# A change to a kernel

A Trainium2 kernel in raw Bass. Each change is traced through the code before it is run; then its result is given, and at the end why.

## The inputs

From the reference program:

~~~python
kernel_name = 'mk_early_fusion_d1_tok_img1024_r4_64d3b9'
~~~

The reference program's inputs, by name, type and shape:

~~~text
x: float32 [8, 512, 256, 4]
txt: float32 [8, 77, 256]
L0_tok_weight: float32 [256, 4]
L0_tok_weighted_sum: float32 [256, 256]
L0_attn_in_proj_weight: float32 [768, 256]
L0_attn_in_proj_bias: float32 [768]
L0_attn_logit_scale: float32 [16, 1, 1]
L0_attn_head_scale: float32 [16, 1, 1]
L0_attn_out_w: float32 [256, 256]
L0_attn_out_b: float32 [256]
L0_ffn_gamma1: float32 [256]
L0_ffn_Wq: float32 [256, 256]
L0_ffn_bq: float32 [256]
L0_ffn_Wdown: float32 [256, 64]
L0_ffn_bdown: float32 [64]
L0_ffn_Wup: float32 [64, 512]
L0_ffn_bup: float32 [512]
L0_ffn_Wo: float32 [256, 256]
L0_ffn_bo: float32 [256]
L0_ffn_gamma2: float32 [256]
L0_ffn_Wg: float32 [256, 8]
L0_ffn_bg: float32 [8]
L0_ffn_We: float32 [8, 256, 256]
~~~

## The kernel

This version passes the check below. Parts that the changes do not touch are left out, as marked.

~~~python
import concourse.bass as bass
from concourse import mybir
from contextlib import ExitStack
F32 = mybir.dt.float32
BF16 = mybir.dt.bfloat16
F16 = mybir.dt.float16
U32 = mybir.dt.uint32
I32 = mybir.dt.int32
ALU = mybir.AluOpType
ACT = mybir.ActivationFunctionType
AX = mybir.AxisListType
P = 128
B = 8
N_IMG, N_TXT = 512, 77
D = 256
KC = D // P
H, HD = 16, 16
FX = D * 4
XC = FX // P
IMG_TILES = N_IMG * B // P
TOKENS = (N_IMG + N_TXT) * B
TILES = -(-TOKENS // P)
TAIL = TOKENS - (TILES - 1) * P
LAT = 64
E = 8
BIG = float(2 ** 120)
RSQRT_MAGIC = 0x5F3759DF
LN_EPS, RMS_EPS = 1e-5, 1e-6
MEAN, RS, NM, RR = range(4)
NR = MEAN
XB = 6
XT = 3
MIX = 4
HEAD = range(TILES - 2, TILES + 1)
AHEAD = 4
WS = 256.0
NBIAS = 3 * D + D + D + D + E
BC = -(-NBIAS // P)
def wait(eng, sem, value):
    if not isinstance(value, int) or value > 0:
        eng.wait_ge(sem, value)
def settle(eng, sem):
    eng.wait_ge(sem, 1)
def tiles_in_order(eng, body, back, ahead, unroll=2, last_ahead=None, start=None, then=None):
    first = -(-(back + 1) // unroll) * unroll
    turns = (TILES - (last_ahead or ahead) - first) // unroll
    for i in range(-ahead if start is None else start, first):
        body(i, i % unroll)
    with eng.Fori(first // unroll, first // unroll + turns) as g:
        for p in range(unroll):
            body(g * unroll + p, p)
    for i in range(first + unroll * turns, TILES + back):
        body(i, i % unroll)
        if then:
            then(i)
def in_tail(head, i):
    if i in HEAD:
        turn = i - HEAD[-1] - 1
        head(turn, turn % 2)
def real(i, k):
    return not isinstance(i, int) or 0 <= i + k < TILES
def build(nc, x, txt, wst_in, w_rep, in_w, logit, head, out_w, g1, wq, wd, bd, wu, bu, bv, bo, bq, bg,
          wo, g2, wg, we, biases, bscale_c, ident_c, amask_c, fmask_c, out):
    with ExitStack() as ctx, ExitStack() as phase1:
        def sb(name, shape, dt=F32, stack=ctx):
            return stack.enter_context(nc.sbuf_tensor(name, shape, dt))
        def halves(name, shape):
            return sb(name + "_h", shape, F16), sb(name + "_l", shape, F16)
        def sem(name):
            return ctx.enter_context(nc.semaphore(name))
# ... lines 71 to 109 left out
        v48 = [sb(f"v48_{p}", [P, 16, 48]) for p in range(2)]
        def sb1(name, shape, dt=F32):
            return sb(name, shape, dt, phase1)
        def halves1(name, shape):
            return sb1(name + "_h", shape, F16), sb1(name + "_l", shape, F16)
        wst = sb1("wst", [P, 2, D])
        wrep = sb1("wrep", [P, 4, D])
        tokw = sb1("tokw", [P, XC, D])
        tokw_h, tokw_l = halves1("tokw", [P, XC, D])
# ... lines 119 to 125 left out
        bu_s = sb1("bu_s", [P, 2 * D])
        bu_h, bu_l = halves1("bu", [P, 2 * D])
        wo_s = sb1("wo_s", [P, KC, D])
        wg_s = sb1("wg_s", [P, KC, E])
        we_s = sb1("we_s", [P, KC, E, D])
        g1_s = sb1("g1_s", [P, KC])
        g2_s = sb1("g2_s", [P, KC])
        gain = {n: sb1(f"gain_{n}", [P, KC]) for n in ("head", "one", "g1", "g2")}
        bias_f = sb1("bias_f", [P, BC])
        bias_s = sb1("bias_s", [P, BC])
        bias_l = [sb1(f"bias_l{k}", [P, BC]) for k in range(3)]
        bias_p = [sb1(f"bias_p{k}", [P, BC], BF16) for k in range(3)]
        am_f = sb1("am_f", [4, P + 512])
        fm_f = sb1("fm_f", [2, P + 512])
        xbuf = [sb1(f"xbuf{b}", [P, XC, P]) for b in range(XB)]
        x_t = [halves1(f"x_t{b}", [P, XC, P]) for b in range(XT)]
        st1 = sb1("st1", [P, TILES, 6])
        warm = sb1("warm", [P, 1])
        bv_s = sb1("bv_s", [P, KC])
        bank = [ctx.enter_context(nc.psum_tensor(f"bank{n}", [P, 512], F32)) for n in range(8)]
        def product(dst, a_h, a_l, b_h, b_l, chunks, start=True, stop=True):
            for c in range(chunks):
                nc.tensor.matmul(dst, a_h(c), b_h(c), start=start and c == 0, stop=False)
                nc.tensor.matmul(dst, a_h(c), b_l(c), start=False, stop=False)
                last = nc.tensor.matmul(dst, a_l(c), b_h(c), start=False, stop=stop and c == chunks - 1)
            return last
        def rows_times(dst, t_h, t_l, w_h, w_l, bias=None):
            last = product(dst, lambda c: t_h[:, c, :], lambda c: t_l[:, c, :], w_h, w_l, KC, stop=bias is None)
            if bias is not None:
                last = nc.tensor.matmul(dst, ones3[:, :], brow[:, bias], start=False, stop=True)
            return last
        wa_in, wf_in, we_in, b_in, tokw_in, c_in, txt_in, txt_zero = (
            sem(n) for n in ("wa_in", "wf_in", "we_in", "b_in", "tokw_in", "c_in", "txt_in", "txt_zero"))
        x_in = [sem(f"x_in{b}") for b in range(XB)]
        tokw_f, tokw_hi, tokw_ready = sem("tokw_f"), sem("tokw_hi"), sem("tokw_ready")
        ls_min, bv_ready = sem("ls_min"), sem("bv_ready")
        parts_ready, brow_in, bu_ready = sem("parts_ready"), sem("brow_in"), sem("bu_ready")
        consts_ready, link1, gains_ready, w_hi = sem("consts_ready"), sem("link1"), sem("gains_ready"), sem("w_hi")
        hi_ready, lo_ready = sem("hi_ready"), sem("lo_ready")
        mix_done, h_ready, st_ready, cf_ready = (sem(n) for n in ("mix_done", "h_ready", "st_ready", "cf_ready"))
        veps_ready, rs_ready, st_txt, cf_txt, nm_ready = (sem(n) for n in ("veps_ready", "rs_ready", "st_txt", "cf_txt", "nm_ready"))
        txt_tiles = TILES - IMG_TILES
        early = IMG_TILES - 8
        lots = []
        def coefficients(pool, lo, hi):
            lots.append(lo)
            n = len(lots)
            if lo < IMG_TILES:
                pool.wait_ge(cf_ready, hi)
            else:
                pool.wait_ge(cf_txt, hi - IMG_TILES)
            mean, rs, nm = (cf_all[:, lo:hi, k:k + 1].squeeze(2) for k in (MEAN, RS, NM))
            nc.gpsimd.tensor_tensor(rs, rs, ln_eps[:, :].to_broadcast([P, hi - lo]), ALU.add)
            nc.gpsimd.tensor_scalar(nm, mean, -1.0, None, ALU.mult).then_inc(veps_ready, 1)
            pool.wait_ge(veps_ready, n)
            nc.gpsimd.tensor_tensor(rs, rs, neghalf[:, lo:hi], ALU.pow).then_inc(rs_ready, 1)
            pool.wait_ge(rs_ready, n)
            nc.gpsimd.tensor_tensor(nm, nm, rs, ALU.mult).then_inc(nm_ready, 1)
            pool.wait_ge(nm_ready, n)
        pieces = [(inw, inw_h, inw_l, "one", c, slice(384 * k, 384 * k + 384)) for c in range(KC) for k in range(2)]
        pieces += [(outw, outw_h, outw_l, "head", c, slice(0, D)) for c in range(KC)]
        attn_pieces = len(pieces)
        pieces += [(wq_s, wq_h, wq_l, "g1", c, slice(0, D)) for c in range(KC)]
        pieces += [(wd_s, wd_h, wd_l, "g1", c, slice(0, 2 * LAT)) for c in range(KC)]
        pieces += [(wo_s, wo_h, wo_l, "one", c, slice(0, D)) for c in range(KC)]
        pieces += [(wg_s, wg_h, wg_l, "g2", c, slice(0, E)) for c in range(KC)]
        ffn_pieces = len(pieces)
        pieces += [(we_s, we_h, we_l, "g2", c, slice(2 * k, 2 * k + 2)) for c in range(KC) for k in range(E // 2)]
        due = {10: range(0, 2), 11: range(2, 4), 12: range(4, 6), 15: range(6, 8), 16: range(8, 10), 17: range(10, 12),
               18: range(12, 14)}
        due |= {20 + k: range(14 + k, 15 + k) for k in range(len(pieces) - 14)}
        WU_AT, TXT_AT, BIAS_AT = 19, 5, 13
        with nc.Block() as block:
            @block.sync
            def _(sp):
                sp.dma_start(wst[:, :, :], wst_in).then_inc(tokw_in, 16)
                sp.dma_start(wrep[:, :, :], w_rep.unsqueeze(0).to_broadcast([P, 4 * D])).then_inc(tokw_in, 16)
                def tile(i):
                    if i >= XB:
                        sp.wait_ge(lo_ready, i - XB + 1)
                    sp.dma_start(xbuf[i % XB][:, :, :], x[i * P:(i + 1) * P, :]).then_inc(x_in[i % XB], 16)
                def load(sem_in, *items):
                    for dst, src in items:
                        sp.dma_start(dst, src).then_inc(sem_in, 16)
                for i in range(4):
                    tile(i)
                full = TILES - 1 - IMG_TILES
                sp.wait_ge(txt_zero, 1)
                load(txt_in, (h_all[:, IMG_TILES:TILES - 1, :], txt[0:full * P, :].rearrange("(n p) f -> p n f", p=P)),
                     (h_all[0:TAIL, TILES - 1, :], txt[full * P:full * P + TAIL, :]))
                for i in range(4, IMG_TILES):
                    tile(i)
                    if i == 5:
                        load(wa_in, (inw[:, :, :], in_w.rearrange("(c p) n -> p c n", p=P)),
                             (outw[:, :, :], out_w.rearrange("(c p) n -> p c n", p=P)), (headw[:, :], head))
                    if i == 7:
                        load(b_in, (bv_s[:, :], bv), (bo_s[:, :], bo.unsqueeze(0).to_broadcast([P, D])),
                             (bq_s[:, :], bq.unsqueeze(0).to_broadcast([P, D])),
                             (bg_s[:, :], bg.unsqueeze(0).to_broadcast([P, E])), (bias_f[:, :], biases),
                             (bias_s[:, :], bscale_c), (ls[:, :], logit.unsqueeze(0).to_broadcast([P, H])))
                    if i == 9:
                        load(wf_in, (wq_s[:, :, :], wq.rearrange("(c p) n -> p c n", p=P)),
                             (wd_s[:, :, :], wd.rearrange("(c p) n -> p c n", p=P)), (wu_s[0:LAT, :], wu), (wu_s[LAT:2 * LAT, :], wu),
                             (bu_s[LAT:LAT + 2, :], bu.unsqueeze(0).to_broadcast([2, 2 * D])), (g1_s[:, :], g1), (g2_s[:, :], g2))
                    if i == 10:
                        load(wf_in, (wo_s[:, :, :], wo.rearrange("(c p) n -> p c n", p=P)),
                             (wg_s[:, :, :], wg.rearrange("(c p) n -> p c n", p=P)), (bd_s[0:LAT, :], bd.unsqueeze(1)), (bd_s[LAT:P, :], bd.unsqueeze(1)))
                    if i == 11:
                        load(c_in, (ident[:, :], ident_c), (am_f[:, :], amask_c), (fm_f[:, :], fmask_c))
                    if 12 <= i < 20 and i % 2 == 0:
                        c, k = (i - 12) // 4, (i - 12) // 2 % 2
                        load(we_in, (we_s[:, c, 4 * k:4 * k + 4, :],
                                     we[4 * k:4 * k + 4, c * P:(c + 1) * P, :].rearrange("e p f -> p e f")))
                sp.wait_ge(parts_ready, 3)
                for k in range(3):
                    sp.dma_start(brow[k:k + 1, :], bias_p[k][:, :]).then_inc(brow_in, 16)
                sp.wait_ge(bu_ready, 1)
                sp.dma_start(wu_b[LAT:LAT + 1, :], bu_h[LAT:LAT + 1, :]).then_inc(brow_in, 16)
                sp.dma_start(wu_b[LAT + 1:LAT + 2, :], bu_l[LAT:LAT + 1, :]).then_inc(brow_in, 16)
                sp.wait_ge(brow_in, 16 * 5)
            @block.scalar
            def _(act):
                act.wait_ge(consts_ready, 1)
                nc.scalar.activation(warm[:, :], ln_eps[:, :], ACT.Copy)
                def high(i):
                    act.wait_ge(x_in[i % XB], 16 * (i // XB + 1))
                    if i >= XT:
                        act.wait_ge(mix_done, i - XT + 1)
                    nc.scalar.activation(x_t[i % XT][0][:, :, :], xbuf[i % XB][:, :, :], ACT.Copy).then_inc(hi_ready, 1)
                def keep(i):
                    act.wait_ge(mix_done, i + 1)
                    nc.scalar.activation(h_all[:, i, :], bank[i % MIX][:, 0:D], ACT.Copy, scale=1.0 / WS).then_inc(h_ready, 1)
                def piece(n):
                    w, w_h, _, of, c, part = pieces[n]
                    if n == 0:
                        act.wait_ge(wa_in, 16 * 3)
                        act.wait_ge(gains_ready, 1)
                    if n == attn_pieces:
                        act.wait_ge(wf_in, 16 * 11)
                        act.wait_ge(gains_ready, 2)
                    if n == ffn_pieces:
                        act.wait_ge(we_in, 16 * 4)
                    nc.scalar.activation(w_h[:, c, part], w[:, c, part], ACT.Identity,
                                         scale=gain[of][:, c:c + 1]).then_inc(w_hi, 1)
                high(0)
                for d in range(4):
                    act.wait_ge(tokw_f, d + 1)
                    nc.scalar.activation(tokw_h[:, 2 * d:2 * d + 2, :], tokw[:, 2 * d:2 * d + 2, :], ACT.Copy).then_inc(tokw_hi, 1)
                for i in range(1, IMG_TILES):
                    high(i)
                    if i >= XT:
                        keep(i - XT)
                    for n in due.get(i, ()):
                        piece(n)
                    if i == WU_AT:
                        nc.scalar.activation(wu_c[0:LAT, :], wu_s[0:LAT, :], ACT.Copy)
                        nc.scalar.activation(wu_b[0:LAT, :], wu_s[0:LAT, :], ACT.Copy)
                        nc.scalar.activation(bu_h[LAT:LAT + 2, :], bu_s[LAT:LAT + 2, :], ACT.Copy)
                        nc.scalar.activation(wu_t[LAT:P, :], wu_s[LAT:P, :], ACT.Copy).then_inc(w_hi, 1)
                for i in range(IMG_TILES - XT, IMG_TILES):
                    keep(i)
            @block.gpsimd
            def _(pool):
                nc.gpsimd.memset(h_all[96:128, TILES - 1, :], 0.0).then_inc(txt_zero, 1)
                pool.wait_ge(txt_zero, 1)
                nc.gpsimd.memset(neghalf[:, :], -0.5)
                nc.gpsimd.memset(onehalf[:, :], 1.5)
                nc.gpsimd.memset(ln_eps[:, :], LN_EPS)
                nc.gpsimd.memset(rms_eps[:, :], RMS_EPS)
                nc.gpsimd.memset(rms_ws[:, :], RMS_EPS * WS * WS)
                nc.gpsimd.memset(gain["one"][:, :], WS)
                nc.gpsimd.memset(ones3[:, :], 1.0)
                nc.gpsimd.memset(kpad[:, :, :, :], 0.0)
                nc.gpsimd.memset(qpad[:, :, :], 0.0)
                for p in range(2):
                    nc.gpsimd.memset(vaug[p][:, :, HD:HD + 1], 1.0)
                for p in range(2):
                    nc.gpsimd.memset(v48[p][:, :, 33:48], 0.0)
                    last = nc.gpsimd.memset(v48[p][:, :, 32:33], 1.0)
                last.then_inc(consts_ready, 1)
                pool.wait_ge(consts_ready, 1)
                nc.gpsimd.memset(lat_l[LAT:LAT + 2, :], 1.0).then_inc(consts_ready, 1)
                pool.wait_ge(consts_ready, 2)
                coefficients(pool, IMG_TILES, TILES)
                pool.wait_ge(wa_in, 16 * 3)
                nc.gpsimd.tensor_scalar(gain["head"][:, :], headw[:, :], WS, None, ALU.mult).then_inc(gains_ready, 1)
                pool.wait_ge(b_in, 16 * 7)
                wide = bv_s[:, :].unsqueeze(2).to_broadcast([P, KC, P])
                nc.gpsimd.tensor_copy(bv_h[:, :, :], wide).then_inc(bv_ready, 1)
                pool.wait_ge(bv_ready, 1)
                nc.gpsimd.tensor_tensor(bv_l[:, :, :], wide, bv_h[:, :, :], ALU.subtract).then_inc(bv_ready, 1)
                pool.wait_ge(wf_in, 16 * 11)
                nc.gpsimd.tensor_scalar(gain["g1"][:, :], g1_s[:, :], WS, None, ALU.mult)
                nc.gpsimd.tensor_scalar(gain["g2"][:, :], g2_s[:, :], WS, None, ALU.mult).then_inc(gains_ready, 1)
                pool.wait_ge(c_in, 16 * 3)
                nc.gpsimd.tensor_copy(am[:, :], am_f[:, :])
                nc.gpsimd.tensor_copy(fm[:, :], fm_f[:, :]).then_inc(consts_ready, 1)
                for lo in range(0, early, 8):
                    coefficients(pool, lo, lo + 8)
            @block.vector
            def _(dve):
                def low(i):
                    dve.wait_ge(hi_ready, i + 1)
                    nc.vector.tensor_tensor(x_t[i % XT][1][:, :, :], xbuf[i % XB][:, :, :], x_t[i % XT][0][:, :, :],
                                            ALU.subtract).then_inc(lo_ready, 1)
                def weight(d):
                    if d == 0:
                        dve.wait_ge(tokw_in, 32)
                    nc.vector.scalar_tensor_tensor(out=tokw[:, 2 * d:2 * d + 2, :], in0=wst[:, :, :], scalar=WS,
                                                   in1=wrep[:, d, :].unsqueeze(1).to_broadcast([P, 2, D]),
                                                   op0=ALU.mult, op1=ALU.mult).then_inc(tokw_f, 1)
                def weight_low(d):
                    dve.wait_ge(tokw_hi, d + 1)
                    nc.vector.tensor_tensor(tokw_l[:, 2 * d:2 * d + 2, :], tokw[:, 2 * d:2 * d + 2, :],
                                            tokw_h[:, 2 * d:2 * d + 2, :], ALU.subtract).then_inc(tokw_ready, 1)
                def stats(i, n, taken, kept):
                    nc.vector.bn_stats(st1[:, i, :], h_all[:, i, :]).then_inc(taken, 1)
                    dve.wait_ge(taken, n)
                    nc.vector.bn_aggr(cf_all[:, i, 0:2], st1[:, i, :]).then_inc(kept, 1)
                def take(i):
                    dve.wait_ge(h_ready, i + 1)
                    stats(i, i + 1, st_ready, cf_ready)
                def text(n):
                    if n == 0:
                        dve.wait_ge(txt_in, 32)
                        dve.wait_ge(consts_ready, 2)
                    stats(IMG_TILES + n, n + 1, st_txt, cf_txt)
                def piece(n):
                    w, w_h, w_l, of, c, part = pieces[n]
                    dve.wait_ge(w_hi, n + 1 if n < 14 else n + 2)
                    nc.vector.scalar_tensor_tensor(out=w_l[:, c, part], in0=w[:, c, part], scalar=gain[of][:, c:c + 1],
                                                   in1=w_h[:, c, part], op0=ALU.mult, op1=ALU.subtract)
                def biases_split():
                    dve.wait_ge(b_in, 16 * 7)
                    n = 0
                    def linked(op):
                        nonlocal n
                        n += 1
                        op.then_inc(link1, 1)
                        dve.wait_ge(link1, n)
                    linked(nc.vector.tensor_tensor(bias_l[0][:, :], bias_f[:, :], bias_s[:, :], ALU.mult))
                    for k in range(3):
                        nc.vector.tensor_copy(bias_p[k][:, :], bias_l[k][:, :]).then_inc(parts_ready, 1)
                        dve.wait_ge(parts_ready, k + 1)
                        if k < 2:
                            linked(nc.vector.tensor_tensor(bias_l[k + 1][:, :], bias_l[k][:, :], bias_p[k][:, :], ALU.subtract))
                    nc.vector.tensor_scalar(ls[:, :], ls[:, :], 4.605170185988091, -20.0, ALU.min, ALU.max).then_inc(ls_min, 1)
                weight(0)
                weight(1)
                weight_low(0)
                low(0)
                weight(2)
                weight_low(1)
                weight(3)
                weight_low(2)
                weight_low(3)
                for i in range(1, IMG_TILES):
                    low(i)
                    if i >= XT:
                        take(i - XT)
                    if TXT_AT <= i < TXT_AT + txt_tiles:
                        text(i - TXT_AT)
                    if i == BIAS_AT:
                        biases_split()
                    for n in due.get(i, ()):
                        piece(n)
                    if i == WU_AT:
                        dve.wait_ge(w_hi, 15)
                        nc.vector.tensor_tensor(wu_c[LAT:P, :], wu_s[LAT:P, :], wu_t[LAT:P, :], ALU.subtract)
                        nc.vector.tensor_tensor(bu_l[LAT:LAT + 2, :], bu_s[LAT:LAT + 2, :], bu_h[LAT:LAT + 2, :],
                                                ALU.subtract).then_inc(bu_ready, 1)
                for i in range(IMG_TILES - XT, IMG_TILES):
                    take(i)
            @block.tensor
            def _(pe):
                def mix(i):
                    pe.wait_ge(lo_ready, i + 1)
                    if i >= MIX:
                        pe.wait_ge(h_ready, i - MIX + 1)
                    t_h, t_l = x_t[i % XT]
                    for c in range(XC):
                        if i == 0 and c % 2 == 0:
                            pe.wait_ge(tokw_ready, c // 2 + 1)
                        last = product(bank[i % MIX][:, 0:D], lambda _: t_h[:, c, :], lambda _: t_l[:, c, :],
                                       lambda _: tokw_h[:, c, :], lambda _: tokw_l[:, c, :], 1,
                                       start=c == 0, stop=c == XC - 1)
                    last.then_inc(mix_done, 1)
                for i in range(IMG_TILES):
                    mix(i)
                pe.wait_ge(c_in, 16 * 3)
        phase1.close()
        xn = sb("xn", [P, D])
        xt = [halves(f"xt{p}", [P, KC, P]) for p in range(2)]
        sq = sb("sq", [P, 2 * H, HD])
        ss = sb("ss", [P, 2 * H])
        half_ss = sb("half_ss", [P, 2 * H])
        shifted = sb("shifted", [P, 2 * H])
        rn = sb("rn", [P, 2 * H])
        rt = sb("rt", [P, 2 * H])
        kr = [sb(f"kr{p}", [P, D]) for p in range(2)]
        qn = sb("qn", [P, H, HD])
        q_t = sb("q_t", [P, 8, 32])
        k_t = sb("k_t", [P, 8, 64])
        smax = sb("smax", [P, 16])
        sc = sb("sc", [P, 16, 32])
        pr = sb("pr", [P, 16, 32])
        pr_t = [sb(f"pr_t{p}", [P, 16, 32]) for p in range(2)]
        rsum = sb("rsum", [P, H])
        on = sb("on", [P, H, HD])
# ... lines 435 to 474 left out
        def ffn_coefficients(pool, j):
# ... lines 476 to 485 left out
            nc.gpsimd.tensor_scalar(cf[:, NM:NM + 1], mv3[:, 0:1], cf[:, RS:RS + 1], -1.0, ALU.mult,
                                    ALU.mult).then_inc(p_ms, 1)
            pool.wait_ge(p_ms, j + 1)
            nc.gpsimd.tensor_tensor(mse[:, :], ms[:, :], rms_eps[:, :], ALU.add).then_inc(p_mse, 1)
# ... lines 490 to 492 left out
            nc.gpsimd.tensor_tensor(cf[:, NR:NR + 1], ms2[:, :], cf[:, NM:NM + 1], ALU.mult)
            nc.gpsimd.tensor_tensor(cf[:, RR:RR + 1], ms2[:, :], cf[:, RS:RS + 1], ALU.mult).then_inc(p_rr, 1)
            settle(pool, consts_ready)
            pool.wait_ge(p_rr, j + 1)
            nc.gpsimd.tensor_copy(cf_all[:, at, :], cf[:, :].unsqueeze(1)).then_inc(p_all, 1)
        names = ("f_hn", "f_hnps", "f_hth", "f_htl", "f_q", "f_down", "f_lat", "f_qraw", "f_qpad", "f_kv", "f_kvt", "f_qt",
                 "f_s", "f_max", "f_sub", "f_exp", "f_prt", "f_av", "f_of", "f_rsum", "f_on", "f_onps", "f_onh", "f_onl",
# ... lines 500 to 507 left out
        EP = 2
        STEPS = E // EP
        def ffn_pe(pe):
            def experts(i, p, s):
                if real(i, -2):
                    wait(pe, f_comb, (i - 2) * STEPS + s - 1)
                    rows_times(b_we[s % 2][:, :], *h2_t[p], lambda c: we_h[:, c, s * EP:(s + 1) * EP, :],
                               lambda c: we_l[:, c, s * EP:(s + 1) * EP, :]).then_inc(f_we, 1)
            def scores(pairs):
                for pair in pairs:
                    for j in range(4):
                        q = slice(32 * j, 32 * j + 32)
                        last = nc.tensor.matmul(b_s3[q, pair * 32:pair * 32 + 32],
                                                fq_t[q, 2 * pair:2 * pair + 2, :].rearrange("r t h -> r (t h)"),
                                                kv_t[q, :, 2 * pair:2 * pair + 2],
                                                start=False, stop=True, skip_group_check=True)
                return last
            def sums(pairs, p):
                for pair in pairs:
                    for j in range(4):
                        q = slice(32 * j, 32 * j + 32)
                        last = nc.tensor.matmul(b_o3[q, pair * 32:pair * 32 + 32], v48[p][q, pair, 16:48],
                                                pr_t[0][q, pair, :], start=True, stop=True)
                return last
            def body(i, p):
# ... lines 533 to 563 left out
                if real(i, 1):
                    pe.wait_ge(p_latl, i + 2)
                    wait(pe, f_kvt, i + 1)
                    nc.tensor.matmul(b_kv[:, :], lat_h[:, :], wu_c[:, :], start=True, stop=False)
                    nc.tensor.matmul(b_kv[:, :], lat_l[:, :], wu_b[:, :], start=False, stop=True).then_inc(f_kv, 1)
                if real(i, 0):
                    settle(pe, c_in)
# ... lines 571 to 594 left out
        def ffn_act(act):
            def body(i, p):
                if real(i, -1):
                    act.wait_ge(f_onps, i)
                    wait(act, f_wo, i - 1)
                    nc.scalar.activation(on_h[:, :, :], b_turn[:, 0:D], ACT.Copy).then_inc(f_onh, 1)
                if real(i, 1):
                    act.wait_ge(f_q, i + 2)
                    wait(act, f_qpad, i + 1)
                    nc.scalar.activation(qraw[:, :], b_q[:, 0:D], ACT.Copy, scale=1.0 / WS).then_inc(f_qraw, 1)
                if real(i, 0):
                    act.wait_ge(f_sub, i + 1)
                    wait(act, f_prt, i)
                    nc.scalar.activation(pr[:, :, :], sc[:, :, :], ACT.Exp, scale=HD ** -0.5).then_inc(f_exp, 1)
                if real(i, 1):
                    act.wait_ge(f_down, i + 2)
# ... lines 611 to 613 left out
                    nc.scalar.activation(lat[:, :], b_down[0:LAT, :], ACT.Identity, bias=bd_s[0:LAT, :],
                                         scale=1.0 / WS).then_inc(f_lat, 1)
                if real(i, -1):
                    act.wait_ge(f_x2, i)
# ... lines 618 to 620 left out
                if real(i, 0):
# ... lines 622 to 625 left out
                    nc.scalar.activation(x1[:, :], h_all[:, at, :].squeeze(1), ACT.Identity,
                                         bias=cf_all[:, at, NM:NM + 1].squeeze(1),
                                         scale=cf_all[:, at, RS:RS + 1].squeeze(1)).then_inc(f_x1, 1)
                if real(i, -1):
                    act.wait_ge(f_h2ps, i)
                    wait(act, f_gate, i - 2)
                    wait(act, f_we, (i - 2) * STEPS)
                    nc.scalar.activation(h2_t[1 - p][0][:, :, :], b_turn[:, 0:D], ACT.Copy).then_inc(f_h2h, 1)
                if real(i, 2):
                    act.wait_ge(f_hnps, i + 3)
                    wait(act, f_down, i + 2)
                    nc.scalar.activation(hn_h[:, :, :], b_hn[:, 0:D], ACT.Copy).then_inc(f_hth, 1)
                if real(i, 3):
                    settle(act, ls_ready)
# ... lines 640 to 642 left out
                    nc.scalar.activation(hn[:, :], h_all[:, at, :].squeeze(1), ACT.Identity,
                                         bias=cf_all[:, at, NR:NR + 1].squeeze(1),
                                         scale=cf_all[:, at, RR:RR + 1].squeeze(1)).then_inc(f_hn, 1)
                if real(i, -1):
                    act.wait_ge(f_gmax, i)
# ... lines 648 to 651 left out
        def ffn_dve(dve):
            def combine(i, p, s):
# ... lines 654 to 661 left out
                for k in range(EP):
# ... lines 663 to 667 left out
                    op = nc.vector.scalar_tensor_tensor(
                        out=(res if e == E - 1 else acc)[:, :], in0=b_we[s % 2][:, k * D:(k + 1) * D],
                        scalar=gate[p][:, e:e + 1], in1=(acc if e else hx2[p])[:, :], op0=ALU.mult, op1=ALU.add)
                    op.then_inc(f_comb if k else f_acc, 1)
            def body(i, p):
                if real(i, -1):
                    dve.wait_ge(f_onh, i)
                    nc.vector.tensor_tensor(on_l[:, :, :], b_turn[:, 0:D], on_h[:, :, :], ALU.subtract).then_inc(f_onl, 1)
                if real(i, 0):
                    dve.wait_ge(f_s, i + 1)
# ... lines 678 to 681 left out
                    nc.vector.tensor_tensor(sc[:, :, :], s3, smax[:, :].unsqueeze(2).to_broadcast([P, 16, 32]),
                                            ALU.subtract).then_inc(f_sub, 1)
                combine(i, p, 0)
                if real(i, 0):
# ... lines 686 to 689 left out
                if real(i, -1):
# ... lines 691 to 695 left out
                    nc.vector.scalar_tensor_tensor(out=x2[:, :], in0=b_wo, scalar=1.0 / WS, in1=x1b[:, :],
                                                   op0=ALU.mult, op1=ALU.add).then_inc(f_x2, 1)
                if real(i, 1):
                    dve.wait_ge(f_qpad, i + 2)
# ... lines 700 to 712 left out
                if real(i, -1):
                    dve.wait_ge(f_h2h, i)
                    nc.vector.tensor_tensor(h2_t[1 - p][1][:, :, :], b_turn[:, 0:D], h2_t[1 - p][0][:, :, :],
                                            ALU.subtract).then_inc(f_h2l, 1)
                if real(i, 0):
                    dve.wait_ge(f_rsum, i + 1)
                    wait(dve, f_onps, i)
                    nc.vector.tensor_tensor(on[:, :, :], of[:, :, 0:HD], rsum[:, :].unsqueeze(2).to_broadcast([P, H, HD]),
                                            ALU.mult).then_inc(f_on, 1)
                if real(i, 2):
                    dve.wait_ge(f_hth, i + 3)
                    nc.vector.tensor_tensor(hn_l[:, :, :], b_hn[:, 0:D], hn_h[:, :, :], ALU.subtract).then_inc(f_htl, 1)
                if real(i, -1):
                    dve.wait_ge(f_gate, i)
                    dve.wait_ge(p_r2, i)
                    wait(dve, f_gexp, i - 1)
                    nc.vector.scalar_tensor_tensor(out=logits[:, :], in0=b_gate, scalar=r2[1 - p][:, :], in1=bg_s[:, :],
                                                   op0=ALU.mult, op1=ALU.add).then_inc(f_logit, 1)
                    dve.wait_ge(f_logit, i)
                    nc.vector.tensor_reduce(gmax[:, :], logits[:, :], AX.X, ALU.max, negate=True).then_inc(f_gmax, 1)
                combine(i, p, 3)
                if real(i, -1):
# ... lines 735 to 737 left out
                    nc.vector.tensor_scalar(gate[1 - p][:, :], gexp[:, :], grec[:, :], r2[1 - p][:, :], ALU.mult,
                                            ALU.mult).then_inc(f_gmul, 1)
            return body
        def ffn_pool(pool):
            def body(i, p):
# ... lines 743 to 747 left out
                if real(i, 1):
                    pool.wait_ge(f_lat, i + 2)
                    wait(pool, f_kv, i + 1)
                    nc.gpsimd.tensor_tensor(lat_l[0:LAT, :], lat[:, :], lat_h[0:LAT, :], ALU.subtract).then_inc(p_latl, 1)
                if real(i, -1):
                    pool.wait_ge(f_ss2, i)
# ... lines 754 to 768 left out
        with nc.Block() as block:
# ... lines 770 to 785 left out
                def scores(pairs):
                    for pair in pairs:
                        for j in range(4):
                            q = slice(32 * j, 32 * j + 32)
                            last = nc.tensor.matmul(b_s[q, pair * 64:pair * 64 + 64], q_t[q, pair, :], k_t[q, pair, :],
                                                    start=False, stop=True, skip_group_check=True)
                    return last
# ... lines 793 to 837 left out
            def _(act):
                nc.scalar.activation(inv_ls[:, :], ls[:, :], ACT.Exp, scale=-2.0).then_inc(ls_ready, 1)
                def body(i, p):
                    if real(i, 3):
                        settle(act, tokw_ready)
                        wait(act, a_xnps, i + 3)
                        at = bass.ds(i + 3, 1)
                        nc.scalar.activation(xn[:, :], h_all[:, at, :].squeeze(1), ACT.Identity,
                                             bias=cf_all[:, at, NM:NM + 1].squeeze(1),
                                             scale=cf_all[:, at, RS:RS + 1].squeeze(1)).then_inc(a_xn, 1)
                    if real(i, 0):
                        act.wait_ge(a_sub, i + 1)
                        wait(act, a_prt, i)
                        nc.scalar.activation(pr[:, :, :], sc[:, :, :], ACT.Exp).then_inc(a_exp, 1)
                    if real(i, -2):
                        settle(act, tokw_ready)
                        act.wait_ge(a_mv, i - 1)
                        nc.scalar.activation(cf_all[:, bass.ds(i - 2, 1), 0:2].squeeze(1), mv[:, :], ACT.Copy).then_inc(a_keep, 1)
                    if real(i, 2):
                        act.wait_ge(a_qkm, i + 3)
                        wait(act, a_ss, i + 2)
                        nc.scalar.activation(sq[:, :, :], b_qk[p][:, :], ACT.Square, scale=1.0 / WS).then_inc(a_sq, 1)
                        wait(act, p_kpad, i + 1)
                        nc.scalar.activation(kr[p][:, :], b_qk[p][:, D:2 * D], ACT.Copy, scale=1.0 / WS).then_inc(a_qkr, 1)
                    if real(i, 3):
                        act.wait_ge(a_xnps, i + 4)
                        wait(act, a_vm, i + 2)
                        nc.scalar.activation(xt[1 - p][0][:, :, :], b_xt[:, 0:D], ACT.Copy).then_inc(a_xth, 1)
                    if real(i, -1):
                        act.wait_ge(a_onps, i)
                        wait(act, a_out, i - 1)
                        nc.scalar.activation(on_h[:, :, :], b_ot[:, 0:D], ACT.Copy).then_inc(a_onh, 1)
                    if real(i, 1):
                        act.wait_ge(a_vm, i + 2)
                        wait(act, a_av, i)
                        nc.scalar.activation(vaug[1 - p][:, :, 0:HD], b_v[:, 0:D], ACT.Copy, scale=1.0 / WS).then_inc(a_v, 1)
                head = ffn_act(act)
                tiles_in_order(act, body, 2, 3, then=lambda i: in_tail(head, i))
            @block.vector
            def _(dve):
# ... lines 878 to 880 left out
                dve.wait_ge(ls_ready, 1)
                nc.vector.tensor_scalar(half_ls[:, 0:H], inv_ls[:, :], 0.5 * WS * WS, None, ALU.mult).then_inc(half_ready, 1)
                dve.wait_ge(half_ready, 1)
                dve.wait_ge(bvec_ps, 1)
                nc.vector.tensor_scalar(bvec[:, :], b_out[:, 0:D], 1.0 / WS, None, ALU.mult).then_inc(bvec_ready, 1)
                def body(i, p):
                    if real(i, 0):
                        dve.wait_ge(a_s, i + 1)
                        nc.vector.tensor_reduce(smax[:, :], s3, AX.X, ALU.max).then_inc(a_max, 1)
                    if real(i, -2):
# ... lines 891 to 894 left out
                        nc.vector.scalar_tensor_tensor(out=hi, in0=b_out[:, 0:D], scalar=1.0 / WS, in1=hi,
                                                       op0=ALU.mult, op1=ALU.add).then_inc(a_h, 1)
                    if real(i, 0):
                        dve.wait_ge(a_max, i + 1)
                        wait(dve, a_exp, i)
                        nc.vector.tensor_tensor(sc[:, :, :], s3, smax[:, :].unsqueeze(2).to_broadcast([P, H, 32]),
                                                ALU.subtract).then_inc(a_sub, 1)
                    if real(i, -2):
                        settle(dve, tokw_ready)
# ... lines 904 to 915 left out
                    if real(i, 1):
                        dve.wait_ge(a_qkr, i + 2)
                        dve.wait_ge(p_rn, i + 2)
                        nc.vector.tensor_tensor(qn[:, :, :], b_qk[1 - p][:, 0:D].rearrange("p (h d) -> p h d", d=HD),
                                                rn[:, 0:H].unsqueeze(2).to_broadcast([P, H, HD]),
                                                ALU.mult).then_inc(a_qk, 1)
                    if real(i, -1):
                        dve.wait_ge(a_rsum, i)
                        wait(dve, a_onps, i - 1)
                        nc.vector.tensor_tensor(on[:, :, :], o3[:, :, 0:HD], rsum[:, :].unsqueeze(2).to_broadcast([P, H, HD]),
                                                ALU.mult).then_inc(a_on, 1)
                    if real(i, 1):
                        dve.wait_ge(a_qk, i + 2)
# ... lines 929 to 931 left out
                    if real(i, 2):
# ... lines 933 to 935 left out
                        nc.vector.scalar_tensor_tensor(out=half_ss[:, :], in0=ss[:, :], scalar=1e-24, in1=half_ls[:, :],
                                                       op0=ALU.max, op1=ALU.mult).then_inc(a_half, 1)
                        dve.wait_ge(a_half, i + 3)
                        nc.vector.tensor_scalar(shifted[:, :].bitcast(U32), half_ss[:, :].bitcast(U32), 1, None,
                                                ALU.logical_shift_right).then_inc(a_shift, 1)
                        dve.wait_ge(a_shift, i + 3)
                        nc.vector.tensor_scalar(rn[:, :].bitcast(I32), shifted[:, :].bitcast(I32), -1.0,
                                                float(RSQRT_MAGIC - (1 << 22)), ALU.mult, ALU.add).then_inc(a_guess, 1)
                    if real(i, -1):
                        dve.wait_ge(a_onh, i)
                        wait(dve, a_out, i - 1)
                        nc.vector.tensor_tensor(on_l[:, :, :], b_ot[:, 0:D], on_h[:, :, :], ALU.subtract).then_inc(a_onl, 1)
                    if real(i, 3):
                        dve.wait_ge(a_xth, i + 4)
                        nc.vector.tensor_tensor(xt[1 - p][1][:, :, :], b_xt[:, 0:D], xt[1 - p][0][:, :, :],
                                                ALU.subtract).then_inc(a_xtl, 1)
                head = ffn_dve(dve)
                tiles_in_order(dve, body, 2, 3, then=lambda i: in_tail(head, i))
            @block.gpsimd
            def _(pool):
                coefficients(pool, early, IMG_TILES)
                def body(i, p):
                    if real(i, 2):
                        n = 11 * (i + 2)
                        for k in range(3):
                            for m, (o, a, b, op) in enumerate(((rt, rn, rn, ALU.mult), (rt, rt, half_ss, ALU.mult),
                                                               (rt, onehalf, rt, ALU.subtract), (rn, rn, rt, ALU.mult))):
                                if k == 0 and m == 0:
                                    pool.wait_ge(a_guess, i + 3)
                                else:
                                    pool.wait_ge(p_newton, n + 4 * k + m)
                                step = nc.gpsimd.tensor_tensor(o[:, :], a[:, :], b[:, :], op)
                                step.then_inc(p_newton if (k, m) != (2, 3) else p_rn, 1)
                        raw = kr[p]
                        settle(pool, consts_ready)
                        pool.wait_ge(a_qkr, i + 3)
                        pool.wait_ge(p_rn, i + 3)
                        wait(pool, a_qkt, i + 2)
                        nc.gpsimd.tensor_tensor(kpad[:, :, 0:4:3, :], raw[:, :].rearrange("p (a s d) -> p a s d", s=2, d=HD),
                                                rn[:, H:].rearrange("p (a s) -> p a s", s=2).unsqueeze(3).to_broadcast([P, 8, 2, HD]),
                                                ALU.mult).then_inc(p_kpad, 1)
                    if real(i, 1):
                        if isinstance(i, int) and i == -1:
                            pool.wait_ge(bvec_ready, 1)
                        settle(pool, consts_ready)
                        pool.wait_ge(a_xn, i + 2)
                        hi = h_all[:, bass.ds(i + 1, 1), :].squeeze(1)
                        nc.gpsimd.tensor_tensor(hi, hi, bvec[:, :], ALU.add).then_inc(p_bias, 1)
                head = ffn_pool(pool)
                def then(i):
                    k = i + 1 - HEAD[0]
                    for j in range(2 * k, 2 * k + 2):
                        if 0 <= j < AHEAD:
                            pool.wait_ge(a_keep, j + 1)
                            ffn_coefficients(pool, j)
                    in_tail(head, i)
                tiles_in_order(pool, body, 2, 3, then=then)
        with nc.Block() as block:
            @block.tensor
            def _(pe):
                tiles_in_order(pe, ffn_pe(pe), 2, 3, start=0)
            @block.scalar
            def _(act):
                tiles_in_order(act, ffn_act(act), 2, 3, start=0)
            @block.vector
            def _(dve):
                tiles_in_order(dve, ffn_dve(dve), 2, 3, start=0)
            @block.gpsimd
            def _(pool):
                tiles_in_order(pool, ffn_pool(pool), 2, 3, last_ahead=AHEAD, start=0)
            @block.sync
            def _(sp):
                with sp.Fori(0, TILES - 1) as i:
                    sp.wait_ge(f_comb, (i + 1) * STEPS)
                    sp.dma_start(out[bass.ds(i * P, P), :], res[:, :]).then_inc(out_done, 16)
                sp.wait_ge(f_comb, TILES * STEPS)
                sp.dma_start(out[(TILES - 1) * P:TOKENS, :], res[0:TAIL, :]).then_inc(out_done, 16)
                sp.wait_ge(out_done, TILES * 16)
def kernel(**inputs):
# ... lines 1015 to 1018 left out
    def rows(t):
        return np.ascontiguousarray(np.swapaxes(t, 0, 1)).reshape(t.shape[0] * t.shape[1], -1)
    def columns(v):
        return v.reshape(KC, P).T
    p, c = np.arange(P), np.arange(512)
    def mask(group, of_row, of_column):
        k = np.arange(group)[:, None]
        return np.concatenate([(of_row(p) == k), (of_column(c) != k) * -BIG], axis=1).astype(np.float32)
# ... lines 1027 to 1048 left out
    for name, v in arrays.items():
        put[f"in_{name}"] = np.ascontiguousarray(v)
        args[name] = nc.dram_tensor(f"in_{name}", v.shape, mybir.dt.from_np(v.dtype), kind="ExternalInput").ap()
    out = nc.dram_tensor("out", (TOKENS, D), F32, kind="ExternalOutput").ap()
# ... lines 1053 to 1057 left out
~~~

## The check

Each version is built for the chip and then run in the instruction-level simulator with its race detector on. The run must end, and the outputs must be finite and agree with the reference within bounds. A version can fail by a data race, a semaphore race, a deadlock, NaN or inf, wrong values, a read of memory that it has not written, or a refusal by the build. The simulator fills memory that was never written with NaN and refuses most reads of bytes that still belong to an earlier tile. The race detector takes semaphore waits and drains, with what follows from them, as order. Queue order serves between TensorE's matmuls and transposes, except in the row-tile case below; on another engine it does not order a compute instruction's write after an earlier compute instruction's read, whatever the distance. It also counts as data races, when nothing orders them, two engines on one PSUM bank and 32-partition quadrant, reads included; two matmuls from different row tiles of one tiling mode into one bank and quadrant; and two Pool instructions in which different Q7 cores both read or both write the same 16 partitions, the cores being counted from each operand's start partition. A wait on an engine's compute instruction covers its earlier compute instructions. Most reads of SBUF or PSUM bytes last written under another tensor's name are refused, padding included.

## Change 1, to the kernel above

~~~diff
--- before.py
+++ after.py
@@ -33,6 +33,7 @@
 MIX = 4
 HEAD = range(TILES - 2, TILES + 1)
 AHEAD = 4
+IDLE = 16
 WS = 256.0
 NBIAS = 3 * D + D + D + D + E
 BC = -(-NBIAS // P)
@@ -141,6 +142,7 @@
         x_t = [halves1(f"x_t{b}", [P, XC, P]) for b in range(XT)]
         st1 = sb1("st1", [P, TILES, 6])
         warm = sb1("warm", [P, 1])
+        idle = sb1("idle", [P, 512], F16)
         bv_s = sb1("bv_s", [P, KC])
         bank = [ctx.enter_context(nc.psum_tensor(f"bank{n}", [P, 512], F32)) for n in range(8)]
         def product(dst, a_h, a_l, b_h, b_l, chunks, start=True, stop=True):
@@ -157,7 +159,9 @@
         wa_in, wf_in, we_in, b_in, tokw_in, c_in, txt_in, txt_zero = (
             sem(n) for n in ("wa_in", "wf_in", "we_in", "b_in", "tokw_in", "c_in", "txt_in", "txt_zero"))
         x_in = [sem(f"x_in{b}") for b in range(XB)]
-        tokw_f, tokw_hi, tokw_ready = sem("tokw_f"), sem("tokw_hi"), sem("tokw_ready")
+        wrep_in = [sem(f"wrep_in{k}") for k in range(2)]
+        tokw_f, tokw_p, tokw_hi, tokw_ready = sem("tokw_f"), sem("tokw_p"), sem("tokw_hi"), sem("tokw_ready")
+        idle_ready = sem("idle_ready")
         ls_min, bv_ready = sem("ls_min"), sem("bv_ready")
         parts_ready, brow_in, bu_ready = sem("parts_ready"), sem("brow_in"), sem("bu_ready")
         consts_ready, link1, gains_ready, w_hi = sem("consts_ready"), sem("link1"), sem("gains_ready"), sem("w_hi")
@@ -198,8 +202,6 @@
         with nc.Block() as block:
             @block.sync
             def _(sp):
-                sp.dma_start(wst[:, :, :], wst_in).then_inc(tokw_in, 16)
-                sp.dma_start(wrep[:, :, :], w_rep.unsqueeze(0).to_broadcast([P, 4 * D])).then_inc(tokw_in, 16)
                 def tile(i):
                     if i >= XB:
                         sp.wait_ge(lo_ready, i - XB + 1)
@@ -207,7 +209,12 @@
                 def load(sem_in, *items):
                     for dst, src in items:
                         sp.dma_start(dst, src).then_inc(sem_in, 16)
-                for i in range(4):
+                tile(0)
+                sp.dma_start(wst[:, :, :], wst_in).then_inc(tokw_in, 16)
+                for k in range(2):
+                    sp.dma_start(wrep[:, 2 * k:2 * k + 2, :], w_rep[2 * k * D:2 * (k + 1) * D].unsqueeze(0).to_broadcast([P, 2 * D])
+                                 ).then_inc(wrep_in[k], 16)
+                for i in range(1, 4):
                     tile(i)
                 full = TILES - 1 - IMG_TILES
                 sp.wait_ge(txt_zero, 1)
@@ -269,8 +276,12 @@
                                          scale=gain[of][:, c:c + 1]).then_inc(w_hi, 1)
                 high(0)
                 for d in range(4):
-                    act.wait_ge(tokw_f, d + 1)
-                    nc.scalar.activation(tokw_h[:, 2 * d:2 * d + 2, :], tokw[:, 2 * d:2 * d + 2, :], ACT.Copy).then_inc(tokw_hi, 1)
+                    if d < 2:
+                        act.wait_ge(tokw_f, d + 1)
+                    else:
+                        act.wait_ge(tokw_p, d - 1)
+                    nc.scalar.activation(tokw_h[:, 2 * d:2 * d + 2, :], tokw[:, 2 * d:2 * d + 2, :], ACT.Copy,
+                                         scale=WS).then_inc(tokw_hi, 1)
                 for i in range(1, IMG_TILES):
                     high(i)
                     if i >= XT:
@@ -286,6 +297,8 @@
                     keep(i)
             @block.gpsimd
             def _(pool):
+                nc.gpsimd.memset(idle[:, :], 0.0).then_inc(idle_ready, 1)
+                pool.wait_ge(idle_ready, 1)
                 nc.gpsimd.memset(h_all[96:128, TILES - 1, :], 0.0).then_inc(txt_zero, 1)
                 pool.wait_ge(txt_zero, 1)
                 nc.gpsimd.memset(neghalf[:, :], -0.5)
@@ -306,6 +319,11 @@
                 pool.wait_ge(consts_ready, 1)
                 nc.gpsimd.memset(lat_l[LAT:LAT + 2, :], 1.0).then_inc(consts_ready, 1)
                 pool.wait_ge(consts_ready, 2)
+                pool.wait_ge(tokw_in, 16)
+                pool.wait_ge(wrep_in[1], 16)
+                for d in range(2, 4):
+                    nc.gpsimd.tensor_tensor(tokw[:, 2 * d:2 * d + 2, :], wst[:, :, :],
+                                            wrep[:, d, :].unsqueeze(1).to_broadcast([P, 2, D]), ALU.mult).then_inc(tokw_p, 1)
                 coefficients(pool, IMG_TILES, TILES)
                 pool.wait_ge(wa_in, 16 * 3)
                 nc.gpsimd.tensor_scalar(gain["head"][:, :], headw[:, :], WS, None, ALU.mult).then_inc(gains_ready, 1)
@@ -330,14 +348,15 @@
                                             ALU.subtract).then_inc(lo_ready, 1)
                 def weight(d):
                     if d == 0:
-                        dve.wait_ge(tokw_in, 32)
-                    nc.vector.scalar_tensor_tensor(out=tokw[:, 2 * d:2 * d + 2, :], in0=wst[:, :, :], scalar=WS,
-                                                   in1=wrep[:, d, :].unsqueeze(1).to_broadcast([P, 2, D]),
-                                                   op0=ALU.mult, op1=ALU.mult).then_inc(tokw_f, 1)
+                        dve.wait_ge(tokw_in, 16)
+                        dve.wait_ge(wrep_in[0], 16)
+                    nc.vector.tensor_tensor(tokw[:, 2 * d:2 * d + 2, :], wst[:, :, :],
+                                            wrep[:, d, :].unsqueeze(1).to_broadcast([P, 2, D]), ALU.mult).then_inc(tokw_f, 1)
                 def weight_low(d):
                     dve.wait_ge(tokw_hi, d + 1)
-                    nc.vector.tensor_tensor(tokw_l[:, 2 * d:2 * d + 2, :], tokw[:, 2 * d:2 * d + 2, :],
-                                            tokw_h[:, 2 * d:2 * d + 2, :], ALU.subtract).then_inc(tokw_ready, 1)
+                    nc.vector.scalar_tensor_tensor(out=tokw_l[:, 2 * d:2 * d + 2, :], in0=tokw[:, 2 * d:2 * d + 2, :], scalar=WS,
+                                                   in1=tokw_h[:, 2 * d:2 * d + 2, :], op0=ALU.mult,
+                                                   op1=ALU.subtract).then_inc(tokw_ready, 1)
                 def stats(i, n, taken, kept):
                     nc.vector.bn_stats(st1[:, i, :], h_all[:, i, :]).then_inc(taken, 1)
                     dve.wait_ge(taken, n)
@@ -370,15 +389,11 @@
                         if k < 2:
                             linked(nc.vector.tensor_tensor(bias_l[k + 1][:, :], bias_l[k][:, :], bias_p[k][:, :], ALU.subtract))
                     nc.vector.tensor_scalar(ls[:, :], ls[:, :], 4.605170185988091, -20.0, ALU.min, ALU.max).then_inc(ls_min, 1)
+                low(0)
                 weight(0)
                 weight(1)
-                weight_low(0)
-                low(0)
-                weight(2)
-                weight_low(1)
-                weight(3)
-                weight_low(2)
-                weight_low(3)
+                for d in range(4):
+                    weight_low(d)
                 for i in range(1, IMG_TILES):
                     low(i)
                     if i >= XT:
@@ -410,6 +425,9 @@
                                        lambda _: tokw_h[:, c, :], lambda _: tokw_l[:, c, :], 1,
                                        start=c == 0, stop=c == XC - 1)
                     last.then_inc(mix_done, 1)
+                pe.wait_ge(idle_ready, 1)
+                for k in range(IDLE):
+                    nc.tensor.matmul(bank[7][:, :], idle[:, 0:P], idle[:, :], start=True, stop=True)
                 for i in range(IMG_TILES):
                     mix(i)
                 pe.wait_ge(c_in, 16 * 3)
~~~

### Trace

1. Hunks in order.
- `IDLE = 16` and `idle`, a phase-1 F16 tile [P, 512], 1024 bytes per partition.
- Semaphores: `wrep_in[0..1]`, `tokw_p` and `idle_ready` are new; `tokw_in` now counts one DMA.
- sync: `tile(0)` goes first, then `wst`, then `wrep` in two halves, then tiles 1 to 3.
- scalar: the `tokw_h` copies wait on `tokw_f` for d of 0 and 1, on `tokw_p` for 2 and 3, and now scale by WS.
- gpsimd: memset of `idle`, with its wait, at the start; two `tokw` multiplies before the text `coefficients`.
- vector: `weight` becomes an unscaled product, `weight_low` applies WS, and `low(0)` comes first with the four `weight_low` calls in a row.
- tensor: 16 matmuls into `bank[7]` before `mix(0)`.

2. DMA slices. For k=0 the source is `w_rep[0:512]` and the destination `wrep[:, 0:2, :]`; for k=1 they are `w_rep[512:1024]` and `wrep[:, 2:4, :]`. Each side holds 512 elements per partition, and the flat [P, 2*D] source into a [P, 2, D] destination has the same form as the old [P, 4*D] into [P, 4, D]. Tiles 0, 1, 2, 3 are each issued once, and 4 onward is unchanged. `x_in[0]` still gets 16 from tile 0 and another 16 from tile 6.

3. Does any reader of `wst` or `wrep` lose its wait? The old `tokw_in, 32` covered both loads. DVE now has `dve.wait_ge(tokw_in, 16)` and `dve.wait_ge(wrep_in[0], 16)`, and calls `weight(0)` and `weight(1)`, which read rows 0 and 1: the first half. Pool waits `tokw_in, 16` and `wrep_in[1], 16` and reads rows 2 and 3: the second half. Each of the three semaphores takes exactly one DMA, so 16 means all of that transfer has landed; the Trainium skill's DMA page says only the full 16 shows it. No partial counts from two transfers can mix.

4. Chunks of `tokw`. DVE writes 0:2 and 2:4, Pool writes 4:6 and 6:8, so the writes are disjoint. ACT for d=0 and 1 waits `tokw_f` 1 and 2; for d=2, `tokw_p >= 1`; for d=3, `tokw_p >= 2`. Could the first Pool increment come from the d=3 instruction? Both are on one Pool queue with the same start partition, and the increments come in that order. ACT's read of 4:6 follows the d=2 multiply.

5. `weight_low(d)` on DVE reads `tokw` and `tokw_h`. It waits only `tokw_hi, d + 1`. For d=2 the Pool write is ordered through `tokw_p` to ACT, then through ACT's `tokw_hi` to DVE, and semaphore order carries along that chain. For d=0 and 1, DVE's own earlier writes come back by `tokw_f` and `tokw_hi`, so this same-engine read does not lean on queue order.

6. Values. ACT produces fp16(256 * t), and DVE computes 256 * t minus that. Formerly `tokw` held (wst * 256) * wrep. WS is a power of two, so apart from subnormals both give the same fp32 number. PE still sees `tokw_h + tokw_l` at scale WS, and `keep` still multiplies by 1.0 / WS. Nobody else printed reads `tokw`. Values stay.

7. Operands. `tensor_tensor` on Pool has all-SBUF fp32 operands, one of them a broadcast; the kernel's `kpad` multiply has that kind of operand too. `scalar_tensor_tensor` with an immediate scalar, an fp32 in0, an fp16 in1 and an fp16 out matches `piece` in dtypes. All start at partition 0, so no DVE instruction has inputs from two quadrants.

8. Does `low(0)` before `weight(0)` make a cycle? `low(0)` waits `hi_ready >= 1`. ACT's `high(0)` needs `consts_ready >= 1` (for `warm`) and `x_in[0]`. Pool reaches the `consts_ready` increment after waits only on its own `idle_ready` and `txt_zero`. Nothing in that chain needs DVE.

9. ACT then waits for `tokw_p`. Pool reaches its multiplies after `consts_ready >= 2`, its own, and after two DMAs issued before SP's `txt_zero` wait. The text `coefficients`, which need `cf_txt` from DVE at turns 5 to 9, stand after the multiplies. Were they before, DVE's `weight_low(2)` would never be reached by a release; in the printed order it is. PE's `mix(0)` needs `lo_ready` 1 and `tokw_ready` 1 to 4, all from that sequence. The chain ends.

10. `lo_ready` after the move: still one increment per `low(i)`, in order 0, 1, 2. SP's tile 6 waits `lo_ready >= 1`: `xbuf[0]` was read by ACT (before `hi_ready` 1) and by DVE (`low(0)`), so the reload is ordered after both. Early completion of `low(0)` only opens this sooner. `mix(35)` waits for 36; the last count agrees.

11. Pool neighbours. `idle` covers partitions 0 to 127 by all cores; the next memset, `h_all[96:128, ...]`, starts at 96, so its cores counted from the start partition differ on partitions 96 to 127. `pool.wait_ge(idle_ready, 1)` lies between them. The multiplies follow the memset of `lat_l[64:66]`, and `pool.wait_ge(consts_ready, 2)` separates these. The following `coefficients` instructions also start at partition 0.

12. Idle matmuls. PE waits `idle_ready >= 1`, so all bytes of `idle[:, 0:P]` and `idle[:, :]` are written under that name. The output [128, 512] fp32 is exactly one 2 KiB bank. Who else uses `bank[7]` in this block? `mix` and `keep` use `bank[i % MIX]`, 0 to 3, and DVE and Pool touch no bank. The 16 writes are from one engine and the same full tile, where queue order serves.

13. Does bank 7 trouble the next block? The matmuls precede every `mix` on PE, and ACT's waits on `mix_done` cover them. `start=True` leaves bits set as any earlier matmul does. The next block's `scores` use `start=False`; their opening matmuls and the bank assignment are in left-out lines, but a group that needs a clear bit would already face bits of unknown state at the start. Zeros, not NaN, lie there in any case. `idle` is freed with `phase1.close()` after the block.

14. Space and counts. The growth is 1 KiB of phase-1 SBUF and four semaphores; lines 71 to 109, 119 to 125 and 500 to 507 hide allocations, so neither total can be formed.

15. Weighing. No fault follows from the printed lines. The riskiest new access is DVE's read of `tokw[:, 4:8]`, written by Pool with no direct wait; `act.wait_ge(tokw_p, d - 1)` followed by `dve.wait_ge(tokw_hi, d + 1)` closes it. The residual risk is an unseen space or semaphore limit, or an unseen use of `bank[7]`. A pass is expected.

Verdict before the run: it passes the check (chance of passing: 88 in 100).

### Result

The version passed the check. It also gave the right result on a Trainium2 chip.

## Why change 1 passed

A near version failed with a data race:

~~~text
RaceCondition: Serialization hazard (Pool instruction with Q7 core 6 writing SBUF partitions 96-111 then Pool instruction with Q7 core 0 writing SBUF partitions 96-111): the earlier instruction is Pool instruction #5 and engine Pool is only synchronized with Pool instructions through #4 when the current instruction issues; two Q7 cores both reading, or both writing, the same 16 SBUF partitions at the same time can corrupt data and hang the Pool engine (seen on trn2 hardware). Make the Pool engine wait for the earlier instruction's completion before it issues the current one.
Earlier instruction:
[cut]
~~~

From that version to this one:

~~~diff
--- before.py
+++ after.py
@@ -299,4 +299,5 @@
             def _(pool):
                 nc.gpsimd.memset(idle[:, :], 0.0).then_inc(idle_ready, 1)
+                pool.wait_ge(idle_ready, 1)
                 nc.gpsimd.memset(h_all[96:128, TILES - 1, :], 0.0).then_inc(txt_zero, 1)
                 pool.wait_ge(txt_zero, 1)
~~~

The change most easily breaks at the head of the gpsimd stream. The new `nc.gpsimd.memset(idle[:, :], 0.0)` starts at partition 0, so core 6 writes partitions 96-111. The next instruction, `nc.gpsimd.memset(h_all[96:128, TILES - 1, :], 0.0)`, starts at 96, and since cores are counted from the operand's start partition, core 0 writes 96-111. The buffers differ, but the hazard is two cores on the same 16 partitions. The line `pool.wait_ge(idle_ready, 1)` makes Pool wait for the first memset's completion before issuing the second. The near version differs only by lacking that line, and its message names exactly this: core 6, then core 0, both writing 96-111, with Pool not synchronized with the earlier instruction. The rule is in the message; the Trainium skill adds that consecutive Pool instructions are no barrier between Q7 cores.

The other new dependencies are closed too: `tokw[:, 4:8]` goes from Pool to ACT by `act.wait_ge(tokw_p, d - 1)` and on to DVE by `dve.wait_ge(tokw_hi, d + 1)`, and each of `tokw_in`, `wrep_in[0]` and `wrep_in[1]` counts one DMA.

The trace in hindsight. The forecast was right. Step 11 decided it: it took the start at 96, counted cores from there and found the wait between the memsets. Step 15 ranked the `tokw` handoff as riskiest, while the near version broke at step 11's place.

Step 14's "four semaphores" is right. Recounted, `wrep_in0`, `wrep_in1`, `tokw_p` and `idle_ready` are indeed four, so that number stands; its "1 KiB" also stands, 512 F16 elements being 1024 bytes. Step 10's "`mix(35)` waits for 36" does not match the code: `IMG_TILES` is 512 * 8 / 128 = 32, so the last is `mix(31)`, waiting for 32. So step 10 is the false one and step 14 is not.

Steps 13 and 14 rested partly on left-out lines; the pass settles the doubts over space and `bank[7]`.

To carry over. When a Pool instruction is added beside one whose operand starts at another partition, count the Q7 cores from each operand's start and look for a completion wait between them, even if the buffers differ.
